# A change to a kernel

A Trainium2 kernel in raw Bass. Each change is traced through the code before it is run; then its result is given, and at the end why.

## The inputs

From the reference program:

~~~python
kernel_name = 'mk_adaln_d1_jaxref_r8_68e664'
_drawn_inputs = setup_inputs
def setup_inputs(seed: int=0):
    np.random.seed(seed)
    _w = jnp.asarray
    def _L0_attn_setup():
        import jax, jax.numpy as jnp
        import numpy as np
        N_HEADS = 16
        HIDDEN = 128
        HEAD_DIM = 64
        BSZ = 4
        SEQ = 128
        SCALE = HEAD_DIM ** (-0.5)
        key = jax.random.key(seed)
        k_x, k_q, k_k, k_v, k_o = jax.random.split(key, 5)
        s = HIDDEN ** (-0.5)
        return {'x': jax.random.normal(k_x, (BSZ, SEQ, HIDDEN), dtype=jnp.float32), 'wq': jax.random.normal(k_q, (N_HEADS * HEAD_DIM, HIDDEN), dtype=jnp.float32) * s, 'wk': jax.random.normal(k_k, (N_HEADS * HEAD_DIM, HIDDEN), dtype=jnp.float32) * s, 'wv': jax.random.normal(k_v, (N_HEADS * HEAD_DIM, HIDDEN), dtype=jnp.float32) * s, 'wo': jax.random.normal(k_o, (HIDDEN, N_HEADS * HEAD_DIM), dtype=jnp.float32) * s}
    _L0_attn_in = _L0_attn_setup()
    def _L0_ffn_setup():
        import jax, jax.numpy as jnp
        import numpy as np
        NUM_EXPERTS = 8
        TOP_K = 2
        ROUTE_SCALE = 1.0
        DIM = 128
        HID = 128
        B, S = (2, 512)
        key = jax.random.key(seed)
        ks = jax.random.split(key, 9)
        sc = 0.05
        return {'x': jax.random.normal(ks[0], (B, S, DIM), dtype=jnp.float32), 'gate_w': jax.random.normal(ks[1], (NUM_EXPERTS, DIM), dtype=jnp.float32) * sc, 'w1': jax.random.normal(ks[2], (NUM_EXPERTS, HID, DIM), dtype=jnp.float32) * sc, 'w2': jax.random.normal(ks[3], (NUM_EXPERTS, DIM, HID), dtype=jnp.float32) * sc, 'w3': jax.random.normal(ks[4], (NUM_EXPERTS, HID, DIM), dtype=jnp.float32) * sc, 'sw1': jax.random.normal(ks[5], (HID, DIM), dtype=jnp.float32) * sc, 'sw2': jax.random.normal(ks[6], (DIM, HID), dtype=jnp.float32) * sc, 'sw3': jax.random.normal(ks[7], (HID, DIM), dtype=jnp.float32) * sc, 'expert_bias': jnp.zeros((NUM_EXPERTS,), dtype=jnp.float32)}
    _L0_ffn_in = _L0_ffn_setup()
    _L0_c = _w((lambda *s: np.random.randn(*s).astype(np.float32) * 0.05)(1, 128))
    _L0_wmod = _w((lambda *s: np.random.randn(*s).astype(np.float32) * 0.05)(128, 6 * 128) * 128 ** (-0.5))
    _d = {'L0_attn_x': _L0_attn_in['x'], 'L0_attn_wq': _L0_attn_in['wq'], 'L0_attn_wk': _L0_attn_in['wk'], 'L0_attn_wv': _L0_attn_in['wv'], 'L0_attn_wo': _L0_attn_in['wo'], 'L0_ffn_gate_w': _L0_ffn_in['gate_w'], 'L0_ffn_w1': _L0_ffn_in['w1'], 'L0_ffn_w2': _L0_ffn_in['w2'], 'L0_ffn_w3': _L0_ffn_in['w3'], 'L0_ffn_sw1': _L0_ffn_in['sw1'], 'L0_ffn_sw2': _L0_ffn_in['sw2'], 'L0_ffn_sw3': _L0_ffn_in['sw3'], 'L0_ffn_expert_bias': _L0_ffn_in['expert_bias'], 'L0_c': _L0_c, 'L0_wmod': _L0_wmod}
    _x0 = _d['L0_attn_x']
    _d['L0_attn_x'] = jax.random.normal(jax.random.fold_in(jax.random.key(seed), 1), (1, 2048, 128), dtype=_x0.dtype)
    del _x0
    return _d
def setup_inputs(seed=0):
    import zlib
    import numpy as np
    out = dict(_drawn_inputs(seed))
    spreads = {'L0_ffn_expert_bias': (0.0, 0.8)}
    factors = {'L0_ffn_gate_w': 6.704,
     'L0_ffn_w1': 5.904,
     'L0_ffn_w2': 5.826,
     'L0_ffn_w3': 5.79,
     'L0_ffn_sw1': 8.0,
     'L0_ffn_sw2': 8.0,
     'L0_ffn_sw3': 8.0}
    for name, (base, spread) in spreads.items():
        noise = np.random.default_rng([zlib.crc32(name.encode()), seed]).standard_normal(out[name].shape)
        drawn = base * np.exp(spread * noise) if base else spread * noise
        out[name] = jnp.asarray(drawn.astype(out[name].dtype))
    for name, factor in factors.items():
        out[name] = (out[name] * factor).astype(out[name].dtype)
    return out
~~~

## The kernel

This version passes the check below. Parts that the changes do not touch are left out, as marked.

~~~python
from contextlib import ExitStack
import concourse.bass as bass
from concourse import mybir
F32 = mybir.dt.float32
F32R = mybir.dt.float32r
ALU = mybir.AluOpType
ACT = mybir.ActivationFunctionType
AX = mybir.AxisListType
P = 128
TOKENS, DIM = 2048, 128
HEADS, HEAD_DIM = 16, 64
BLOCKS = TOKENS // P
CHUNKS = HEADS
POSITIONS = P * CHUNKS
HALF = POSITIONS // 2
BANK = 512
TILES = CHUNKS
PAIRS = TILES // 2
UNITS = 2 * HEADS
EXPERTS, HID = 8, 128
SCALE = HEAD_DIM ** -0.5
EPS = 1e-5
PROBS = 8
PV_BANK, JOB_BANK, PEAK_BANK = 4, 5, 6
# ... lines 25 to 37 stand in the diff
READY_BLOCKS = 12
PROJECTIONS = [("q", 0), ("k", 0), ("k", 1), ("q", 1), ("v", 0), ("v", 1)]
def key_tile(kt):
    return kt // 8, kt % 8 // 2, kt % 2
def chunk_of(kt):
    half, pair, odd = key_tile(kt)
    return half * 8 + pair * 2 + odd
def side_jobs(half, sums=True, project=True, pairs=True, early=True, last_unit=False):
    places = [[] for _ in range(4 * PAIRS)]
    for place, (kind, i) in LONG_JOBS[half].items():
        if sums if kind in ("sum", "out") else pairs if kind == "shift" else project:
            places[place].append((kind, i))
    if pairs:
        for i in range(EARLY_PAIRS, PEAK_PAIRS):
            places[2 * (i - EARLY_PAIRS) + 1].append(("pair", i))
    if early:
        for i in range(EARLY_PAIRS):
            places[2 * (PEAK_PAIRS - EARLY_PAIRS + i) + 1].append(("pair", i))
    if project:
# ... lines 57 to 63 stand in the diff
            places[place].append(job)
    return [places[4 * step:4 * step + 4] for step in range(PAIRS)]
def build(nc, x, wq, wk, wv, wo, gate_w, w1, w2, w3, sw1, sw2, sw3, expert_bias, cond, wmod, out):
    with ExitStack() as ctx:
        def sb(name, shape, dt=F32):
            return ctx.enter_context(nc.sbuf_tensor(name, shape, dt))
        def sem(name):
            return ctx.enter_context(nc.semaphore(name))
# ... lines 72 to 82 left out
        k_hi = sb("k_hi", [P, 2, HALF], F32R)
        k_swap_hi = sb("k_swap_hi", [P, 2, HALF], F32R)
        d_hi = sb("d_hi", [P, 2, HALF], F32R)
# ... lines 86 to 92 stand in the diff
        minus_col = sb("minus_col", [P, 1])
        v_sb = sb("v_sb", [P, 2, CHUNKS * HEAD_DIM])
        probs = sb("probs", [P, PROBS, HALF])
# ... lines 96 to 102 stand in the diff
        ident = sb("ident", [P, P])
        ones = sb("ones", [P, P])
        eps = sb("eps", [P, 1])
# ... lines 106 to 120 left out
        earlier = sb("earlier", [P, EXPERTS, EXPERTS])
        ps = ctx.enter_context(nc.psum_tensor("ps", [P, 8, BANK], F32))
# ... lines 123 to 127 left out
        first_loaded = sem("first_loaded")
        x_loaded, cond_loaded, wmod_loaded = sem("x_loaded"), sem("cond_loaded"), sem("wmod_loaded")
        w_loaded = {n: sem(n + "_loaded") for n in ("wq", "wk", "wv", "wo", "ffn", "small")}
        consts, minus_ready, shifts_zero = sem("consts"), sem("minus_ready"), sem("shifts_zero")
        cond_exp, mod_ready, mod_psum = sem("cond_exp"), sem("mod_ready"), sem("mod_psum")
        ln_step, std_ready = sem("ln_step"), sem("std_ready")
        normed, normed_pool = sem("normed"), sem("normed_pool")
        folded = sem("folded")
        first_turned = sem("first_turned")
        turned = sem("turned")
        kept = sem("kept")
        warm, shift_ln_ready = sem("warm"), sem("shift_ln_ready")
        dve_chain = sem("dve_chain")
        head_copied = sem("head_copied")
        job_full, job_free = sem("job_full"), sem("job_free")
# ... lines 143 to 155 stand in the diff
        PROLOGUE_JOBS = len(PROJECTIONS) + 1
        def jobs_at(t):
            return PROLOGUE_JOBS if isinstance(t, int) and t == 0 else t * (2 * JOBS_PER_HEAD) + (PROLOGUE_JOBS - 1)
        class Job:
            def __init__(self, earlier, bank=JOB_BANK):
                self.earlier, self.full = earlier, earlier + 1
                self.ps = ps[:, bank, :]
        class Tail:
            def __init__(self, n):
                self.n, self.full = n, n + 1
                self.bank = PEAK_BANK + n % 2 if n < TAIL_PAIRED else PEAK_BANK + 1
                self.earlier = n - 1 if n < TAIL_PAIRED else n
# ... lines 168 to 178 stand in the diff
                for half in (0, 1):
                    final_head = last and p == 1
                    plan = side_jobs(half, sums=not (first and p == 0 and half == 0), project=not final_head,
# ... lines 182 to 192 stand in the diff
                                         for s in plan for pl in s for kind, _ in pl)
        LAST_SUM = Job(LAST_JOBS, PEAK_BANK + 1)
        TAIL = [("turn", 0), ("turn", 1), ("turn", 2), ("logits", 0), ("weights", 0), ("weights", 1), ("weights", 2),
# ... lines 196 to 237 left out
        def layernorm_apply(eng, src, dst, blocks):
            for b in blocks:
                eng.tensor_scalar(dst[:, b, :], src[:, b, :], mean_var[:, b, 0:1], rstd[:, b:b + 1],
                                  ALU.subtract, ALU.mult).then_inc(normed, 1)
# ... lines 242 to 264 left out
        weights_ready = sem("weights_ready")
        select_ready = sem("select_ready")
        bcast, bcast_kept = sem("bcast"), sem("bcast_kept")
        weighted_ready = sem("weighted_ready")
        ups, silued, inner_ready, inner_w_ready = sem("ups"), sem("silued"), sem("inner_ready"), sem("inner_w_ready")
        downs, out_ready = sem("downs"), sem("out_ready")
# ... lines 271 to 277 left out
        def spread(pe, m):
# ... lines 279 to 281 left out
            if e == 0:
                pe.wait_ge(tail_free, tail("weights", g).full)
# ... lines 284 to 290 left out
        def keep_spread(act, m):
# ... lines 292 to 298 left out
            act.copy(token_weight[n % 4], ps[:, n % 2, :]).then_inc(bcast_kept, 1)
        def weigh_tokens(pool, m):
# ... lines 301 to 307 left out
            pool.tensor_tensor(weighted[m % 2], hT[:, g * BANK:(g + 1) * BANK], token_weight[n % 4],
                               ALU.mult).then_inc(weighted_ready, 1)
        def ffn_pe(pe, tail_job, project):
# ... lines 311 to 322 left out
            for m in range(ITEMS):
# ... lines 324 to 330 left out
                if m == 0:
                    pe.wait_ge(o_copied, UNITS)
                if m == 1:
                    pe.wait_ge(job_free, LAST_JOBS)
                    pe.wait_ge(mid_ready, HEADS - 1)
# ... lines 336 to 342 stand in the diff
                    tail_job(*LATE_AFTER[m])
            down(ITEMS - 1)
        def gating_act(act, kind, i):
            job = tail(kind, i)
            act.wait_ge(tail_full, job.full)
            cols = slice(i * BANK, (i + 1) * BANK)
# ... lines 349 to 351 left out
            if kind == "logits":
                blocks = gating_blocks(i)
                act.activation(gate_exp[:, blocks[0]:blocks[-1] + 1, :],
                               job.ps[:, 0:len(blocks) * EXPERTS].rearrange("p (b e) -> p b e", e=EXPERTS), ACT.Exp,
                               scale=-1.0).then_inc(tail_free, 1)
            if kind == "weights":
                act.copy(weightT[:, cols], job.ps[0:LOW_ROW + EXPERTS, :]).then_inc(tail_free, 1)
# ... lines 359 to 374 left out
        def gate(dve, link, i):
            dve.wait_ge(tail_free, tail("logits", i).full)
# ... lines 377 to 394 left out
            dve.tensor_tensor(weight_nat[:, at, LOW_ROW:LOW_ROW + EXPERTS], gate_den[:, at], weight_hi[:, at, :],
                              ALU.subtract).then_inc(weights_ready, 1)
        def ffn_dve(dve, link):
# ... lines 398 to 404 left out
            for m in range(ITEMS):
# ... lines 406 to 409 left out
                if e == EXPERTS:
                    dve.tensor_tensor(inner_w[m % 2], silu_sb[m % 2], banks(m)[1], ALU.mult).then_inc(inner_ready, 1)
                    dve.wait_ge(inner_ready, m + 1)
                    dve.engine_nop().then_inc(inner_w_ready, 1)
                else:
                    dve.tensor_tensor(inner[m % 2], silu_sb[m % 2], banks(m)[1], ALU.mult).then_inc(inner_ready, 1)
                    dve.wait_ge(inner_ready, m + 1)
                    dve.tensor_tensor(inner_w[m % 2], inner[m % 2], token_weight[routed(m) % 4],
                                      ALU.mult).then_inc(inner_w_ready, 1)
                if m == LATE_STATS:
                    dve.wait_ge(mid_ready, HEADS)
# ... lines 421 to 429 left out
        def ffn_store(sp):
            for g in range(GROUPS):
                sp.wait_ge(out_ready, g + 1)
                sp.dma_start(out[0, g * BANK:(g + 1) * BANK, :].rearrange("(b p) d -> p b d", p=P),
                             x_out[g % 2].rearrange("p (b d) -> p b d", d=DIM)).then_inc(stored[g % 2], 16)
            for n in (0, 1):
                sp.wait_ge(stored[n], 16 * (GROUPS // 2))
        @block.sync
        def _(sp):
            sp.dma_start(x_in[:, 0, :], x[0, 0:P, :]).then_inc(first_loaded, 16)
            sp.dma_start(wmod_nat[:, 0:768], wmod).then_inc(wmod_loaded, 16)
# ... lines 441 to 444 left out
            sp.dma_start(x_in[:, 1:16, :], x[0, P:2048, :].rearrange("(b p) d -> p b d", p=P)).then_inc(x_loaded, 16)
            sp.dma_start(wv_nat.rearrange("p (b d) -> p b d", d=DIM),
                         wv.rearrange("(b p) d -> p b d", p=P)).then_inc(w_loaded["wv"], 16)
            sp.dma_start(wo_nat, wo.rearrange("h (c d) -> h c d", d=P)).then_inc(w_loaded["wo"], 16)
            sp.dma_start(gate_nat[:, :], gate_w).then_inc(w_loaded["small"], 16)
            sp.dma_start(bias_row[:, :], expert_bias.rearrange("(a e) -> a e", a=1)).then_inc(w_loaded["small"], 16)
            def send_shift(job, target_half):
                sp.wait_ge(job_free, job.full)
# ... lines 453 to 457 left out
            def swap(parity, i, src, dst, signal):
                cols = slice(i * BANK, (i + 1) * BANK)
                for at, to in ((HEAD_DIM, 0), (0, HEAD_DIM)):
                    sp.dma_start(dst[to:to + HEAD_DIM, parity, cols].bitcast(F32),
                                 src[at:at + HEAD_DIM, parity, cols].bitcast(F32)).then_inc(signal, 16)
# ... lines 463 to 471 stand in the diff
            sp.dma_start(w3_nat, w3.rearrange("e f d -> f e d")).then_inc(w_loaded["ffn"], 16)
            sp.dma_start(w2_nat, w2.rearrange("e d f -> d e f")).then_inc(w_loaded["ffn"], 16)
            sp.dma_start(sw1_nat, sw1).then_inc(w_loaded["ffn"], 16)
# ... lines 475 to 482 stand in the diff
                local = 0
                for p, half, head, unit, plan in units(t):
                    for places in plan:
                        for jobs in places:
                            for kind, i in jobs:
# ... lines 488 to 499 stand in the diff
            act.dma_start(cond_c[:, 0:1], cond.rearrange("a d -> d a")).then_inc(cond_loaded, 16)
            act.wait_ge(consts, 4)
# ... lines 502 to 504 left out
            act.activation(cond_c[:, 1:2], cond_c[:, 0:1], ACT.Exp, scale=-1.0).then_inc(cond_exp, 1)
# ... lines 506 to 521 left out
            def side(job, kind, i, parity):
                cols = slice(i * BANK, (i + 1) * BANK)
                if kind in ("q", "k"):
                    act.wait_ge(job_full, job.full)
                    act.copy((q_hi if kind == "q" else k_hi)[:, parity, cols], job.ps).then_inc(hi_ready, 1)
                    if kind == "k":
                        act.copy(k_raw[:, P + i * BANK:P + (i + 1) * BANK], job.ps).then_inc(raw_ready, 1)
# ... lines 529 to 546 stand in the diff
                if (kind, i) == ("pair", 0):
                    for n in range(len(FIRST_SETUP), len(FIRST_SETUP + SECOND_SETUP)):
                        keep_setup(n)
                    layernorm_root(act, range(1, BLOCKS), 2)
                    act.wait_ge(shift_ln_ready, 1)
                    for b in range(1, POOL_FROM):
                        act.activation(x_mid[:, b, :], x_in[:, b, :], ACT.Identity, scale=rstd[:, b:b + 1],
# ... lines 554 to 556 left out
                    act.activation(wo_nat, wo_nat, ACT.Copy, scale=mod[:, 2:3]).then_inc(folded, 1)
                    act.wait_ge(w_loaded["ffn"], 96)
                    act.activation(w2_nat, w2_nat, ACT.Copy, scale=mod[:, 5:6]).then_inc(folded, 1)
                    act.activation(sw2_nat, sw2_nat, ACT.Copy, scale=mod[:, 5:6]).then_inc(folded, 1)
                    act.activation(std[:, 0:1], eps[:, :], ACT.Exp)
                if kind == "pair":
                    for n in setup_after.get(i, []):
                        keep_setup(n)
                if kind == "v" and i == 0:
                    act.wait_ge(kept, len(SETUP))
# ... lines 567 to 576 stand in the diff
                    if half == 0 and not last_head:
                        copy_head(head + 1)
                    for step, places in enumerate(plan):
                        for place, jobs in enumerate(places):
                            if place < 2:
                                kt = 2 * step + place
                                act.wait_ge(scored, unit * TILES + (kt + 1))
                                if not (first and kt < PROBS):
                                    old = kt - PROBS
                                    if kt % 2 == 0:
                                        act.wait_ge(pv_done, unit * PAIRS + (old // 2 + 1))
                                    act.wait_ge(added, unit * (TILES - 1) + (adds(old % TILES)
                                                - (TILES - 1 if old < 0 else 0)))
                                act.activation(probs[:, kt % PROBS, :],
                                               ps[:, 2 * place:2 * place + 2, :].rearrange("p a b -> p (a b)"),
                                               ACT.Exp, scale=SCALE).then_inc(exped, 1)
# ... lines 593 to 611 stand in the diff
            keep_spread(act, 1)
            ffn_act(act)
        @block.gpsimd
        def _(pool):
            pool.memset(ident[:, :], 0.0).then_inc(consts, 1)
            pool.memset(ones[:, :], 1.0).then_inc(consts, 1)
# ... lines 618 to 622 left out
            pool.memset(earlier[:, :, :], 0.0).then_inc(consts, 1)
            pool.wait_ge(consts, 5)
            for e in range(1, EXPERTS):
                pool.memset(earlier[:, e, 0:e], 1.0).then_inc(consts, 1)
            pool.wait_ge(shift_ln_ready, 1)
            for b in range(POOL_FROM, BLOCKS):
                pool.tensor_scalar(x_mid[:, b, :], x_in[:, b, :], mean_var[:, b, 0:1], rstd[:, b:b + 1],
                                   ALU.subtract, ALU.mult).then_inc(normed_pool, 1)
            def add_tile(unit, half, kt):
                pool.wait_ge(exped, unit * TILES + (kt + 1))
                total = acc[:, half, :]
                if kt > 1:
                    pool.wait_ge(added, unit * (TILES - 1) + (kt - 1))
                pool.tensor_tensor(total, total if kt > 1 else probs[:, 0, :], probs[:, kt % PROBS, :],
                                   ALU.add).then_inc(added, 1)
            def body(t):
# ... lines 639 to 645 stand in the diff
        def _(dve):
            links = [0]
            def link(ins):
                links[0] += 1
                ins.then_inc(dve_chain, 1)
                dve.wait_ge(dve_chain, links[0])
# ... lines 652 to 654 left out
            dve.tensor_tensor(cond_c[:, 1:2], cond_c[:, 0:1], cond_c[:, 3:4], ALU.mult).then_inc(mod_psum, 1)
# ... lines 656 to 664 left out
            dve.tensor_scalar(h_head[:, :], ps[:, 4, 0:P], mod[:, 1:2], mod[:, 0:1],
                              ALU.mult, ALU.add).then_inc(head_copied, 1)
            gates = mod[:, 2:6:3]
            link(dve.tensor_scalar(mod_t[:, 0, :], gates, 0.0, None, ALU.is_ge))
            link(dve.tensor_scalar(mod_t[:, 1, :], mod_t[:, 0, :], 2.0, -1.0, ALU.mult, ALU.add))
            link(dve.tensor_tensor(mod_t[:, 2, :], mod_t[:, 1, :], gates, ALU.mult))
            link(dve.tensor_scalar(mod_t[:, 3, :], mod_t[:, 2, :], 0.25, None, ALU.max))
            dve.tensor_tensor(gates, mod_t[:, 3, :], mod_t[:, 1, :], ALU.mult).then_inc(mod_ready, 1)
            dve.wait_ge(consts, 3)
            link(dve.tensor_tensor(minus_col[:, :], ident[:, 0:1], ident[:, HEAD_DIM:HEAD_DIM + 1], ALU.add))
            dve.tensor_scalar(minus[:, :], minus_col[:, 0:1].broadcast_to([P, P]), -1.0, None,
                              ALU.mult).then_inc(minus_ready, 1)
            dve.tensor_scalar(k_raw[:, 0:P], ones[:, :], 0.0, None, ALU.mult)
            dve.tensor_scalar(shifts[:, :, :].rearrange("p a b -> p (a b)"),
                              ones[:, 0:1].broadcast_to([P, 2 * BANK]), 0.0, None, ALU.mult).then_inc(shifts_zero, 1)
            def low_q(job, i, parity, casts):
                cols = slice(i * BANK, (i + 1) * BANK)
                dve.wait_ge(hi_ready, casts)
                dve.tensor_tensor(q_lo[:, parity, cols], job.ps, q_hi[:, parity, cols],
# ... lines 684 to 696 stand in the diff
                                  ALU.max).then_inc(peak_free, 1)
                if i == PEAK_PAIRS - 1:
# ... lines 699 to 701 left out
            def keep_shift(job, target_unit, target_half):
                dve.wait_ge(job_full, job.full)
                if not (isinstance(target_unit, int) and target_unit < 2):
                    dve.wait_ge(shift_ready, target_unit * 32 - 32)
                dve.tensor_copy(shift_sb[:, target_half, :], job.ps[0:8, 0:P]).then_inc(job_free, 1)
            def invert(part, job):
                n = BANK // INVERSES
# ... lines 709 to 721 stand in the diff
                dve.tensor_tensor(x_mid[:, at, :], job.ps[:, 0:DIM][:, None, :], x_in[:, at, :],
                                  ALU.add).then_inc(mid_ready, 1)
            jobs = 0
            for kind, i in PROLOGUE:
                if (kind, i) == ("pair", 0):
# ... lines 727 to 729 left out
                    link(dve.tensor_tensor(shift_ln[:, :], mean_var[:, :, 0], rstd[:, :], ALU.mult))
                    dve.tensor_scalar(shift_ln[:, :], shift_ln[:, :], -1.0, None, ALU.mult).then_inc(shift_ln_ready, 1)
                if kind == "pair":
                    pair(i % PEAK_PAIRS, i, i // PEAK_PAIRS, PEAK_BANK - i % 2 * 2)
                if kind == "q":
                    low_q(Job(jobs, PROLOGUE_BANKS[jobs]), i, 0, PROJECTIONS.index((kind, i)) + 1)
# ... lines 736 to 742 stand in the diff
            def body(t):
                local = 0
                for p, half, head, unit, plan in units(t):
                    last_unit = isinstance(t, int) and t == END_T and p == 1 and half == 1
                    if last_unit:
                        dve.wait_ge(mid_ready, READY_BLOCKS)
                        layernorm_stats(dve, link, x_mid, range(READY_BLOCKS))
                        layernorm_rstd(dve, link, range(READY_BLOCKS), 3)
                        layernorm_apply(dve, x_mid, x_in, range(READY_BLOCKS))
                        make_select(dve)
                        link(dve.memset(weight_nat, 0.0))
                    for places in plan:
                        for jobs in places:
                            for kind, i in jobs:
                                job = Job(jobs_at(t) + local)
                                if kind == "pair":
                                    target = unit + (1 if i >= EARLY_PAIRS else 2)
                                    pair(i, target * PEAK_PAIRS + i, target, PEAK_BANK)
                                if kind == "low q":
                                    low_q(Job(jobs_at(t) + (local - 1)), i, 1 - p,
                                          head * CASTS + (CASTS + PROJECTIONS.index(("q", i)) + 1))
# ... lines 764 to 770 stand in the diff
                                    scale_outputs(Job(jobs_at(t) + (local - 1)), unit, 1 - half)
                                if kind == "out":
                                    add_head(head - 1, job)
                                if kind == "shift":
                                    keep_shift(job, unit + 1, 1 - half)
                                if kind == "logits":
# ... lines 777 to 783 stand in the diff
            add_head(HEADS - 1, LAST_SUM)
            ffn_dve(dve, link)
        @block.tensor
        def _(pe):
# ... lines 788 to 832 left out
                mm = pe.matmul(ps[:, 5, i:i + 1], wmod_nat[:, i * P:(i + 1) * P], cond_c[:, 1:2], start=True, stop=True)
            mm.then_inc(mod_psum, 1)
# ... lines 835 to 841 stand in the diff
                    w = wqT if kind == "q" else wkT
                    for k in range(4):
                        at = i * BANK + k * P
# ... lines 845 to 849 left out
            def pair(i, pairs_earlier, target_head, target_parity, target_half, bank, banks_used=1):
# ... lines 851 to 859 left out
                cols = slice(stretch % 2 * BANK, (stretch % 2 + 1) * BANK)
# ... lines 861 to 865 left out
            def turn_shift(job, target_unit, head_before):
                pe.wait_ge(job_free, job.earlier)
# ... lines 868 to 871 left out
            def tail_job(kind, i):
                job = tail(kind, i)
                if job.n == 0:
                    pe.wait_ge(peak_free, UNITS * PEAK_PAIRS)
                if job.earlier > 0:
                    pe.wait_ge(tail_free, job.earlier)
# ... lines 878 to 892 left out
            def scores(p, half, head, unit, kt):
                slot = 2 * (kt % 2)
                chunks, k, odd = key_tile(kt)
                cols = slice(chunks * BANK + k * P, chunks * BANK + (k + 1) * P)
# ... lines 897 to 901 left out
                if not (first and kt < 2):
                    pe.wait_ge(exped, unit * TILES + (kt - 1))
                if kt == 0 and half == 0:
                    pe.wait_ge(swapped_d, head * D_SWAPS + D_SWAPS)
# ... lines 906 to 914 left out
                if kt < 2:
                    if kt == 0:
                        pe.wait_ge(shift_ready, unit * 32 + 32)
# ... lines 918 to 921 left out
            def weigh(p, unit, kt):
                if kt == 0 and not (isinstance(unit, int) and unit == 0):
                    pe.wait_ge(o_copied, unit)
                pe.wait_ge(exped, unit * TILES + (kt + 1))
# ... lines 926 to 932 left out
            def sum_unit(job, unit_done, half_done):
                pe.wait_ge(job_free, job.earlier)
                pe.wait_ge(added, unit_done * (TILES - 1) + (TILES - 1))
                for b in range(2):
                    at = slice(HEAD_DIM * b, HEAD_DIM * (b + 1))
                    mm = pe.matmul(job.ps[at, :], ones[:, 0:HEAD_DIM], acc[:, half_done, b * BANK:(b + 1) * BANK],
                                   start=True, stop=True, tile_position=(0, HEAD_DIM * b))
# ... lines 940 to 946 stand in the diff
                                       start=(half == 0 and k == 0), stop=(half == 1 and k == 3))
                mm.then_inc(out_full, 1)
            jobs = 0
            for kind, i in PROLOGUE:
# ... lines 951 to 961 left out
                job = Job(jobs, PROLOGUE_BANKS[jobs]) if kind in COUNTED else None
                if kind in ("q", "k", "v"):
                    side(job, kind, i, 1)
                if kind == "shift":
                    turn_shift(job, 0, None)
# ... lines 967 to 973 stand in the diff
            pe.wait_ge(job_free, PROLOGUE_JOBS)
            def body(t):
                local = 0
                for p, half, head, unit, plan in units(t):
                    first = isinstance(t, int) and t == 0 and p == 0 and half == 0
                    for step, places in enumerate(plan):
                        for place, jobs in enumerate(places):
                            if place < 2:
                                scores(p, half, head, unit, 2 * step + place)
                            elif step > 0:
                                weigh(p, unit, 2 * (step - 1) + place - 2)
                            elif not first:
                                weigh(p if half else 1 - p, unit - 1, TILES - 4 + place)
                            for kind, i in jobs:
                                job = Job(jobs_at(t) + local)
                                if kind in ("q", "k", "v"):
                                    side(job, kind, i, head + 2)
                                if kind == "pair" and i >= EARLY_PAIRS:
                                    pair(i, (unit + 1) * PEAK_PAIRS + i, head + half, p if half == 0 else 1 - p,
                                         1 - half, PEAK_BANK)
                                if kind == "pair" and i < EARLY_PAIRS:
                                    pair(i, (unit + 2) * PEAK_PAIRS + i, head + 1, 1 - p, half, PEAK_BANK)
                                if kind == "sum":
                                    sum_unit(job, unit - 1, 1 - half)
                                if kind == "out":
                                    project(head - 1, job)
                                if kind == "shift":
                                    turn_shift(job, unit + 1, head if half == 0 and not first else None)
# ... lines 1002 to 1008 stand in the diff
                tail_job(kind, i)
            spread(pe, 0)
            spread(pe, 1)
            pe.wait_ge(tail_free, TAIL_PAIRED)
            sum_unit(LAST_SUM, UNITS - 1, 1)
            ffn_pe(pe, tail_job, project)
# ... lines 1015 to 1017 left out
def kernel(**inputs):
# ... lines 1019 to 1024 left out
    for name in _INS:
        a = _np.ascontiguousarray(inputs[name])
        arrays[f"in_{name}_dram"] = a
        args.append(nc.dram_tensor(f"in_{name}_dram", a.shape, _mybir.dt.from_np(a.dtype), kind="ExternalInput").ap())
    for i, (shape, dtype) in enumerate(_OUTS):
        dt = _mybir.dt.from_np(_np.dtype(dtype))
        args.append(nc.dram_tensor(f"out_{i}_dram", shape, dt, kind="ExternalOutput").ap())
# ... lines 1032 to 1035 left out
~~~

## The check

Each version is built for the chip and then run in the instruction-level simulator with its race detector on. The run must end, and the outputs must be finite and agree with the reference within bounds. A version can fail by a data race, a semaphore race, a deadlock, NaN or inf, wrong values, a read of memory that it has not written, or a refusal by the build. The simulator fills memory that was never written with NaN and refuses most reads of bytes that still belong to an earlier tile. The race detector takes semaphore waits and drains, with what follows from them, as order. Queue order serves between TensorE's matmuls and transposes, except in the row-tile case below; on another engine it does not order a compute instruction's write after an earlier compute instruction's read, whatever the distance. It also counts as data races, when nothing orders them, two engines on one PSUM bank and 32-partition quadrant, reads included; two matmuls from different row tiles of one tiling mode into one bank and quadrant; and two Pool instructions in which different Q7 cores both read or both write the same 16 partitions, the cores being counted from each operand's start partition. A wait on an engine's compute instruction covers its earlier compute instructions. Most reads of SBUF or PSUM bytes last written under another tensor's name are refused, padding included.

## Change 1, to the kernel above

~~~diff
--- before.py
+++ after.py
@@ -25,13 +25,18 @@
 PEAK_PAIRS, STRETCHES = 16, 4
 EARLY_PAIRS = 4
 LONG_JOBS = (
-    {3: ("q", 0), 7: ("k", 0), 11: ("k", 1), 14: ("sum", 0), 23: ("out", 0), 25: ("shift", 0)},
-    {3: ("q", 1), 7: ("v", 0), 11: ("v", 1), 14: ("sum", 0), 25: ("shift", 0)},
+    {3: ("q", 0), 6: ("sum", 0), 15: ("k", 0), 19: ("k", 1), 23: ("out", 0), 25: ("shift", 0)},
+    {3: ("q", 1), 7: ("v", 0), 10: ("sum", 0), 23: ("v", 1), 25: ("shift", 0)},
 )
-LOW_PLACES = ({4: ("low q", 0), 8: ("step k", 0), 10: ("low k", 0), 12: ("step k", 1), 16: ("low k", 1)},
-              {4: ("low q", 1)})
+LOW_PLACES = (
+    {4: ("low q", 0), 16: ("step k", 0), 17: ("low k", 0), 20: ("step k", 1), 21: ("low k", 1)},
+    {4: ("low q", 1)},
+)
 INVERSES = 4
-SCALE_PLACES = {14: ("inv", 0), 15: ("inv", 1), 17: ("inv", 2), 18: ("inv", 3), 19: ("scale", 0)}
+SCALE_PLACES = (
+    {7: ("inv", 0), 8: ("inv", 1), 10: ("inv", 2), 11: ("inv", 3), 12: ("scale", 0)},
+    {10: ("inv", 0), 11: ("inv", 1), 14: ("inv", 2), 16: ("inv", 3), 17: ("scale", 0)},
+)
 COUNTED = ("q", "k", "v", "sum", "shift")
 JOBS_PER_HEAD = 10
 LAST_UNIT_JOBS = {8: ("turn", 0), 9: ("turn", 1), 10: ("turn", 2), 11: ("logits", 0)}
@@ -57,7 +62,7 @@
         for place, job in LOW_PLACES[half].items():
             places[place].append(job)
     if sums:
-        for place, job in SCALE_PLACES.items():
+        for place, job in SCALE_PLACES[half].items():
             places[place].append(job)
     if last_unit:
         for place, job in LAST_UNIT_JOBS.items():
@@ -86,7 +91,6 @@
         d_lo = sb("d_lo", [P, 2, HALF], F32R)
         d_swap_hi = sb("d_swap_hi", [P, 2, HALF], F32R)
         d_swap_lo = sb("d_swap_lo", [P, 2, HALF], F32R)
-        d_raw = sb("d_raw", [P, 2, BANK])
         k_raw = sb("k_raw", [P, P + HALF])
         shifts = sb("shifts", [P, 2, BANK], F32R)
         minus = sb("minus", [P, P], F32R)
@@ -96,7 +100,6 @@
         acc = sb("acc", [P, 2, HALF])
         oT = sb("oT", [P, 2, BANK])
         o_raw = sb("o_raw", [P, BANK])
-        inv_sum = sb("inv_sum", [P, BANK])
         w1T = sb("w1T", [P, EXPERTS + 1, HID])
         w3T = sb("w3T", [P, EXPERTS + 1, HID])
         w2T = sb("w2T", [P, EXPERTS + 1, DIM])
@@ -143,13 +146,13 @@
         peak_full, peak_free = sem("peak_full"), sem("peak_free")
         tail_full, tail_free = sem("tail_full"), sem("tail_free")
         hi_ready = sem("hi_ready")
-        raw_ready, d_hi_ready, d_lo_ready = sem("raw_ready"), sem("d_hi_ready"), sem("d_lo_ready")
+        raw_ready, step_ready, d_hi_ready = sem("raw_ready"), sem("step_ready"), sem("d_hi_ready")
         swapped_hi, swapped_d = sem("swapped_hi"), sem("swapped_d")
         peak_ready = sem("peak_ready")
         shift_ready = sem("shift_ready")
         scored, exped, pv_done, o_copied = sem("scored"), sem("exped"), sem("pv_done"), sem("o_copied")
         added = sem("added")
-        part_inverted, scaled = sem("part_inverted"), sem("scaled")
+        part_inverted = sem("part_inverted")
         out_full, mid_ready = sem("out_full"), sem("mid_ready")
         stored = [sem("stored0"), sem("stored1")]
         block = ctx.enter_context(nc.Block())
@@ -168,11 +171,9 @@
                 self.ps = ps[:, self.bank, :]
         def adds(kt):
             return max(1, kt)
-        def pairs_of_heads(eng, body):
-            body(0)
-            with eng.Fori(1, HEADS // 2 - 1) as t:
+        def pairs_of_heads(body):
+            for t in range(HEADS // 2):
                 body(t)
-            body(HEADS // 2 - 1)
         def units(t):
             first, last = (isinstance(t, int) and t == 0), (isinstance(t, int) and t == HEADS // 2 - 1)
             for p in (0, 1):
@@ -182,11 +183,10 @@
                                      pairs=not (final_head and half == 1), early=not final_head,
                                      last_unit=final_head and half == 1)
                     yield p, half, t * 2 + p, t * 4 + (2 * p + half), plan
-        PROLOGUE = PROJECTIONS[:3] + [("pair", i) for i in range(8)] + [("low k", 0), ("low k", 1)] \
-            + PROJECTIONS[3:4] \
+        PROLOGUE = PROJECTIONS[:3] + [("low k", 0), ("low k", 1)] + [("pair", i) for i in range(8)] + PROJECTIONS[3:4] \
             + [("pair", i) for i in range(8, PEAK_PAIRS)] + [("shift", 0)] + PROJECTIONS[4:] \
             + [("pair", i) for i in range(PEAK_PAIRS, PEAK_PAIRS + EARLY_PAIRS)]
-        PROLOGUE_BANKS = (6, 7, 3, 3, 3, 3, 3)
+        PROLOGUE_BANKS = (6, 4, 5, 3, 3, 3, 3)
         CASTS, SWAPS, D_SWAPS = 4, 64, 128
         END_T = HEADS // 2 - 1
         LAST_JOBS = jobs_at(END_T) + sum(kind in COUNTED for _, _, _, _, plan in units(END_T)
@@ -336,7 +336,7 @@
                 pe.matmul(banks(m)[0], w1T[:, e, :], rhs, start=True, stop=True)
                 pe.matmul(banks(m)[1], w3T[:, e, :], rhs, start=True, stop=True).then_inc(ups, 1)
                 if m == 1:
-                    project(HEADS - 1, LAST_SUM)
+                    project(HEADS - 1, Job(LAST_SUM.full, PEAK_BANK + 1))
                 if m >= 1:
                     down(m - 1)
                 if m in LATE_AFTER:
@@ -463,9 +463,11 @@
             def swap_hi(casts, i, parity):
                 sp.wait_ge(hi_ready, casts)
                 swap(parity, i, k_hi, k_swap_hi, swapped_hi)
-            def swap_d(ready, signal, i, parity, src, dst):
-                sp.wait_ge(signal, ready)
-                swap(parity, i, src, dst, swapped_d)
+            def swap_d(steps, job, i, parity):
+                sp.wait_ge(d_hi_ready, steps)
+                swap(parity, i, d_hi, d_swap_hi, swapped_d)
+                sp.wait_ge(job_free, job.full)
+                swap(parity, i, d_lo, d_swap_lo, swapped_d)
             for i in (0, 1):
                 swap_hi(2 + i, i, 0)
             sp.dma_start(w1_nat, w1.rearrange("e f d -> f e d")).then_inc(w_loaded["ffn"], 16)
@@ -475,8 +477,7 @@
             sp.dma_start(sw3_nat, sw3).then_inc(w_loaded["ffn"], 16)
             sp.dma_start(sw2_nat, sw2).then_inc(w_loaded["ffn"], 16)
             for i in (0, 1):
-                swap_d(i + 1, d_hi_ready, i, 0, d_hi, d_swap_hi)
-                swap_d(i + 1, d_lo_ready, i, 0, d_lo, d_swap_lo)
+                swap_d(i + 1, Job(1 + i), i, 0)
             sp.wait_ge(shifts_zero, 1)
             send_shift(Job(4), 0)
             def body(t):
@@ -488,12 +489,11 @@
                                 if kind == "k":
                                     swap_hi(head * CASTS + (CASTS + 2 + i), i, 1 - p)
                                 if kind == "low k":
-                                    swap_d(head * 2 + (3 + i), d_hi_ready, i, 1 - p, d_hi, d_swap_hi)
-                                    swap_d(head * 2 + (3 + i), d_lo_ready, i, 1 - p, d_lo, d_swap_lo)
+                                    swap_d(head * 2 + (3 + i), Job(jobs_at(t) + (local - 1)), i, 1 - p)
                                 if kind == "shift":
                                     send_shift(Job(jobs_at(t) + local), 1 - half)
                                 local += kind in COUNTED
-            pairs_of_heads(sp, body)
+            pairs_of_heads(body)
             ffn_store(sp)
         @block.scalar
         def _(act):
@@ -529,18 +529,19 @@
                 if kind == "v":
                     act.wait_ge(job_full, job.full)
                     act.copy(v_sb[:, parity, cols], job.ps).then_inc(job_free, 1)
-            def round_step(job, i, parity):
-                act.wait_ge(job_free, job.full)
-                act.copy(d_hi[:, parity, i * BANK:(i + 1) * BANK], d_raw[:, i, :]).then_inc(d_hi_ready, 1)
+            def round_step(job, i, parity, steps):
+                act.wait_ge(step_ready, steps)
+                act.copy(d_hi[:, parity, i * BANK:(i + 1) * BANK], job.ps).then_inc(d_hi_ready, 1)
             def copy_head(head):
                 if isinstance(head, int):
                     act.copy(h_head[:, :], hT[:, head * P:(head + 1) * P]).then_inc(head_copied, 1)
                 else:
                     act.copy(h_head[:, :], hT[:, bass.ds(head * P, P)]).then_inc(head_copied, 1)
-            def copy_pv(unit_done):
+            sums = []
+            def copy_pv(unit_done, sum_before):
                 act.wait_ge(pv_done, PAIRS * unit_done)
-                if not (isinstance(unit_done, int) and unit_done == 1):
-                    act.wait_ge(scaled, unit_done - 1)
+                if sum_before is not None:
+                    act.wait_ge(job_free, sum_before)
                 act.copy(o_raw[:, :], ps[:, PV_BANK, :]).then_inc(o_copied, 1)
             jobs = 0
             for kind, i in PROLOGUE:
@@ -567,10 +568,10 @@
                 if kind in COUNTED:
                     side(Job(jobs, PROLOGUE_BANKS[jobs]), kind, i, 0)
                 if kind == "low k":
-                    round_step(Job(1 + i), i, 0)
+                    round_step(Job(1 + i, PROLOGUE_BANKS[1 + i]), i, 0, i + 1)
                 jobs += kind in COUNTED
             def body(t):
-                local, k_jobs = 0, {}
+                local = 0
                 for p, half, head, unit, plan in units(t):
                     first = isinstance(t, int) and t == 0 and p == 0 and half == 0
                     last_head = isinstance(t, int) and t == END_T and p == 1
@@ -593,19 +594,19 @@
                             for kind, i in jobs:
                                 if kind in COUNTED:
                                     side(Job(jobs_at(t) + local), kind, i, 1 - p)
-                                if kind == "k":
-                                    k_jobs[i] = Job(jobs_at(t) + local)
                                 if kind == "low k":
-                                    round_step(k_jobs[i], i, 1 - p)
+                                    round_step(Job(jobs_at(t) + (local - 1)), i, 1 - p, head * 2 + (3 + i))
+                                if kind == "sum":
+                                    sums.append(jobs_at(t) + local + 1)
                                 if kind in ("turn", "logits"):
                                     gating_act(act, kind, i)
                                 local += kind in COUNTED
                         if step == 0 and not first:
-                            copy_pv(unit)
+                            copy_pv(unit, sums[-1] if sums else None)
                         if step == 1 and last_head and half == 1:
                             layernorm_root(act, range(READY_BLOCKS), 3)
-            pairs_of_heads(act, body)
-            copy_pv(UNITS)
+            pairs_of_heads(body)
+            copy_pv(UNITS, sums[-1])
             for kind, i in EPILOGUE:
                 gating_act(act, kind, i)
             keep_spread(act, 0)
@@ -639,7 +640,7 @@
                 for p, half, head, unit, plan in units(t):
                     for kt in range(1, TILES):
                         add_tile(unit, half, kt)
-            pairs_of_heads(pool, body)
+            pairs_of_heads(body)
             for m in range(ITEMS):
                 weigh_tokens(pool, m)
         @block.vector
@@ -684,13 +685,13 @@
                                   ALU.subtract).then_inc(job_free, 1)
             def step_k(job, i, copies):
                 dve.wait_ge(raw_ready, copies)
-                dve.tensor_tensor(d_raw[:, i, :], job.ps, k_raw[:, i * BANK:(i + 1) * BANK],
-                                  ALU.subtract).then_inc(job_free, 1)
-            def low_k(i, parity, steps):
+                dve.tensor_tensor(job.ps, job.ps, k_raw[:, i * BANK:(i + 1) * BANK],
+                                  ALU.subtract).then_inc(step_ready, 1)
+            def low_k(job, i, parity, steps):
                 cols = slice(i * BANK, (i + 1) * BANK)
                 dve.wait_ge(d_hi_ready, steps)
-                dve.tensor_tensor(d_lo[:, parity, cols], d_raw[:, i, :], d_hi[:, parity, cols],
-                                  ALU.subtract).then_inc(d_lo_ready, 1)
+                dve.tensor_tensor(d_lo[:, parity, cols], job.ps, d_hi[:, parity, cols],
+                                  ALU.subtract).then_inc(job_free, 1)
             def pair(i, pairs_earlier, target_unit, bank):
                 dve.wait_ge(peak_full, pairs_earlier + 1)
                 dve.tensor_reduce(peak_parts[:, :, i // STRETCHES, i % STRETCHES], ps[:, bank:bank + 2, :], AX.X,
@@ -709,13 +710,11 @@
                 cols = slice(part * n, (part + 1) * n)
                 if part == 0:
                     dve.wait_ge(job_full, job.full)
-                dve.reciprocal(inv_sum[:, cols], job.ps[:, cols]).then_inc(
-                    job_free if part == INVERSES - 1 else part_inverted, 1)
+                dve.reciprocal(job.ps[:, cols], job.ps[:, cols]).then_inc(part_inverted, 1)
             def scale_outputs(job, unit_done, half_done):
-                dve.wait_ge(part_inverted, unit_done * (INVERSES - 1))
-                dve.wait_ge(job_free, job.full)
+                dve.wait_ge(part_inverted, unit_done * INVERSES)
                 dve.wait_ge(o_copied, unit_done)
-                dve.tensor_tensor(oT[:, half_done, :], o_raw[:, :], inv_sum[:, :], ALU.mult).then_inc(scaled, 1)
+                dve.tensor_tensor(oT[:, half_done, :], o_raw[:, :], job.ps, ALU.mult).then_inc(job_free, 1)
             def add_head(head, job):
                 at = slice(head, head + 1) if isinstance(head, int) else bass.ds(head, 1)
                 dve.wait_ge(out_full, head + 1)
@@ -736,7 +735,7 @@
                 if kind == "k":
                     step_k(Job(jobs, PROLOGUE_BANKS[jobs]), i, i + 1)
                 if kind == "low k":
-                    low_k(i, 0, i + 1)
+                    low_k(Job(1 + i, PROLOGUE_BANKS[1 + i]), i, 0, i + 1)
                 if kind == "shift":
                     keep_shift(Job(jobs, PROLOGUE_BANKS[jobs]), 0, 0)
                 jobs += kind in COUNTED
@@ -764,7 +763,7 @@
                                 if kind == "step k":
                                     step_k(Job(jobs_at(t) + (local - 1)), i, head * 2 + (3 + i))
                                 if kind == "low k":
-                                    low_k(i, 1 - p, head * 2 + (3 + i))
+                                    low_k(Job(jobs_at(t) + (local - 1)), i, 1 - p, head * 2 + (3 + i))
                                 if kind == "inv":
                                     invert(i, Job(jobs_at(t) + (local - 1)))
                                 if kind == "scale":
@@ -777,7 +776,7 @@
                                     dve.wait_ge(consts, 5 + EXPERTS - 1)
                                     gate(dve, link, 0)
                                 local += kind in COUNTED
-            pairs_of_heads(dve, body)
+            pairs_of_heads(body)
             for part in range(INVERSES):
                 invert(part, LAST_SUM)
             scale_outputs(LAST_SUM, UNITS, 1)
@@ -835,7 +834,8 @@
             turn_weights(2)
             turn_weights(3)
             def side(job, kind, i, heads_copied):
-                pe.wait_ge(job_free, job.earlier)
+                if job.earlier >= len(set(PROLOGUE_BANKS)) - 1:
+                    pe.wait_ge(job_free, job.earlier)
                 if kind in ("q", "k"):
                     if kind == "q" and i == 0:
                         pe.wait_ge(head_copied, heads_copied)
@@ -940,7 +940,6 @@
                 mm.then_inc(job_full, 1)
             def project(head, job):
                 pe.wait_ge(job_free, job.earlier)
-                pe.wait_ge(scaled, head * 2 + 2)
                 for half in range(2):
                     for k in range(4):
                         mm = pe.matmul(job.ps[:, 0:DIM], oT[:, half, k * P:(k + 1) * P], wo2[:, 4 * half + k, :],
@@ -967,7 +966,9 @@
                 jobs += kind in COUNTED
                 if kind == "pair":
                     if i == 0:
-                        pe.wait_ge(job_free, 2)
+                        pe.wait_ge(job_free, 1)
+                    if i == 1:
+                        pe.wait_ge(job_free, 3)
                     pair(i % PEAK_PAIRS, i, 0, 0, i // PEAK_PAIRS, PEAK_BANK - i % 2 * 2, 2)
                     for n in setup_after.get(i, []):
                         turn_weights(n)
@@ -1002,7 +1003,7 @@
                                 if kind in ("turn", "logits"):
                                     tail_job(kind, i)
                                 local += kind in COUNTED
-            pairs_of_heads(pe, body)
+            pairs_of_heads(body)
             for kt in (TILES - 2, TILES - 1):
                 weigh(1, UNITS - 1, kt)
             for kind, i in EPILOGUE:
~~~

### Trace

1. The diff by hunk.
 - `LONG_JOBS`, `LOW_PLACES`, `SCALE_PLACES`: places move, and scale places become per half.
 - `d_raw`, `inv_sum`: buffers removed. `d_lo_ready`, `scaled`: semaphores removed. `step_ready`: added.
 - `pairs_of_heads`: the `Fori` becomes a Python loop, and every call loses its engine argument.
 - `PROLOGUE`: the low k jobs move before the pairs. `PROLOGUE_BANKS` becomes (6,4,5,3,3,3,3).
 - Last project: takes `Job(LAST_SUM.full, PEAK_BANK + 1)`.
 - SP `swap_d`: waits `d_hi_ready`, then `job_free`.
 - ACT `round_step` and `copy_pv`: new waits, and a `sums` list.
 - DVE `step_k`, `invert`: now work in place in the job's PSUM bank; `low_k`, `scale_outputs` read that bank.
 - PE `side`: skips the wait while `job.earlier` < 3. `project` loses `scaled`. Prologue pairs 0 and 1 wait `job_free` 1 and 3.

2. Job numbers. Half 0 counts q, sum, k0, k1, shift; half 1 counts q, v0, sum, v1, shift: ten per head. The first unit omits its sum, so t=0 has 19: 7+19 = 26, and `jobs_at(1)` = 20+6 = 26. These agree. `local - 1` at places 16/17 is k0 (place 15) and at 20/21 is k1 (19), since nothing counted falls between. Inv and scale at 7..12 follow sum at 6, before k0 at 15. In half 1 they follow sum at 10 and end at 17, before v1 at 23. At place 10 the sum is appended before inv 0. Every index names the intended job.

3. Is the in-place key step ordered? ACT copies k to `k_hi` and `k_raw`. DVE waits `raw_ready`, which covers both ACT reads, then writes `job.ps` and increments `step_ready`. ACT waits `step_ready`, reads the bank and increments `d_hi_ready`. DVE waits that, reads the bank and increments `job_free`. PE's next writer waits `job.earlier`. Bank 5 is therefore never touched by two engines at once. Each DVE instruction has one PSUM tensor input, and the output is 4-byte fp32, which the Trainium skill's PSUM page allows VectorE to write.

4. Is the prologue ordered? Jobs 0, 1, 2 have earlier = 0, 1, 2, below len({6,4,5,3}) − 1 = 3, so none waits. Bank 4 held the first transposed block, read by the `h_head` instruction; PE waits `head_copied` at q0, ahead of k0 and k1. Bank 5 held the modulation sums; the printed `h_head` read of `mod` comes after them, but the instructions evacuating them are left out. Pair 0 writes banks 6,7 after `job_free` 1 (q0). Pair 1 writes 4,5 after 3 (both low k). DVE issues low_q, low_k 0, low_k 1 in that order, so counts 1, 2, 3 each have one meaning. Job 3 uses bank 3 after `job_free` 3. The banks of `turn_weights` are not printed.

5. Can the prologue deadlock? ACT runs q0, k0, k1, round 0, round 1, then pair 0's work. DVE runs low_q, step 0, step 1, low 0, low 1, then pair 0. PE has issued all three projections before pair 0 asks for anything. Each wait has its producer ahead of any wait on PE's pairs.

6. What did the dropped `job_free` wait also order? DVE writes zeros with `dve.tensor_scalar(k_raw[:, 0:P], ones[:, :], 0.0, None, ALU.mult)`, and that instruction has no increment. `step_k` for k0 reads `k_raw[:, 0:512]`, those 128 columns included. Before, PE's k0 waited `job_free` 1 from `low_q`, later on DVE than the zeroing, so PE to ACT to `raw_ready` carried the order. Now k0 skips that wait. `shifts_zero` is waited only on SP, after the swaps. No printed semaphore chain replaces it, unless one of PE lines 845-849 does.

7. How serious is that? Between the write and the read stand the `shifts` write, `low_q`, and waits on `hi_ready` and `raw_ready` that need matmuls and ACT copies. The skill's VectorE page measured a same-engine read after write stale for consecutive operations, and says one intervening DVE operation removes it; here two intervene. The stated check denies queue order to a write after an earlier read; this is a read after a write at a distance. The values are right in practice; whether the detector asks for a semaphore edge here stays open. It is the one live suspicion.

8. Does the body deadlock, middle unit? PE's sum at place 6 waits for Pool's 15 adds of the previous unit, whose exps all precede it and whose scores PE already issued. DVE inv at 7 follows. Scale at 12 waits `o_copied` = unit: ACT's copy after step 0, needing PE's weigh at places 2, 3. PE's k0 at 15 waits that scale. ACT's low k at 17 needs DVE's step at 16. PE's k1 at 19 needs DVE's low at 17, whose ACT side needs PE's work only up to place 17. No cycle.

9. Is `o_raw` or `oT` overwritten early? `copy_pv(unit, sums[-1])` waits the full count of the last sum. At unit 2 that is the sum of unit 0, issued in unit 1, whose scale read the earlier `o_raw`; `job_free` now follows that scale. At unit 1 the list is empty and nothing was copied before. `project` at place 23 waits `job_free` through k1, past both scales. `add_head` waits `out_full` before DVE reaches the next `oT` write. `part_inverted` reaches 4 per sum, and the wait is `unit_done * 4`; the last is 128 for 32 sums.

10. Moved reads. `k_raw` for the next head: ACT's round of k1 has already waited `step_ready`, after DVE's read. Early pairs begin at place 25, past k1 at 19; their `hi_ready` waits are not printed, but the cast order q0, k0, k1, q1 is unchanged. v1 at 23 is covered by shift's wait at 25. `swap_d` reads `d_lo` after `job_free` of its own k job.

11. The end. `LAST_SUM` uses bank 7. `scale_outputs` increments `job_free` to `LAST_SUM.full`, and project waits exactly that before writing bank 7. `copy_pv(UNITS, sums[-1])` waits the final counted job. In the last unit, inv 0 and 1 lie among the turn and logits jobs; inv 0 waits on the sum at place 10, which PE can issue, and the gate at 11 follows PE and ACT at 11. No circular wait appears.

12. Unrolling makes every `t` an int, so the comparison in `side` and the list in `copy_pv` are ordinary integers. All five call sites are changed. No use of a removed name remains in the printed lines.

13. Weighing. The new PSUM ownership chain is closed by `step_ready`, `d_hi_ready` and `job_free`; the riskiest new access, project over bank 7, is closed by `pe.wait_ge(job_free, job.earlier)` with `LAST_SUM.full`. The remaining danger is the `k_raw` zero columns of step 6, a possible data race rather than a certain one. A pass is the likelier forecast.

Verdict before the run: it passes the check (chance of passing: 66 in 100).

### Result

The version failed with a data race.

~~~text
RaceCondition: Single-core race (core 0)
READ(k_raw) without proper synchronization with prior op WRITE(k_raw) which is DVE instruction #18, but this READ is only synchronized with DVE instructions through #16.
Prior Instruction I-4503 : DVE TensorScalarPtr out=[dt.float32@k_raw_set:[[1152, 128], [1, 128]]] in=[dt.float32@ones_set:[[128, 128], [1, 128]], 0] op0=AluOpType.mult reverse0=False op1=AluOpType.bypass reverse1=False apply_transpose=False is_tensor_scalar_addr=False is_scalar_tensor_tensor=False is_tensor_tensor_scan=False negate_second_output=False 
Current Instruction I-4508 : DVE TensorTensor wait:S[raw_ready]>=1 out=[dt.float32@ps_set+2048:[[4096, 128], [1, 512]]] in=[dt.float32@ps_set+2048:[[4096, 128], [1, 512]], dt.float32@k_raw_set:[[1152, 128], [1, 512]]] op=AluOpType.subtract  update:S[step_ready]++1
~~~

## Trying a fix

Step 6 found this: I-4503, DVE #18, is the zeroing of `k_raw[:, 0:P]`; I-4508, the first `step_k`, waits only `raw_ready` 1. Coverage through #16 likely ends at the linked `minus_col`. A repair must make DVE wait past the zeroing; `shifts_zero` follows it.

~~~diff
--- before.py
+++ after.py
@@ -679,4 +679,5 @@
             dve.tensor_scalar(shifts[:, :, :].rearrange("p a b -> p (a b)"),
                               ones[:, 0:1].broadcast_to([P, 2 * BANK]), 0.0, None, ALU.mult).then_inc(shifts_zero, 1)
+            dve.wait_ge(shifts_zero, 1)
             def low_q(job, i, parity, casts):
                 cols = slice(i * BANK, (i + 1) * BANK)
~~~

The wait on `shifts_zero` covers DVE's earlier instructions, so the zeroing is complete before any `step_k` reads `k_raw`. Its producer stands just ahead on DVE, so it cannot deadlock, and no count changes. What remains is a second fault behind the first: the run stopped in the prologue, and the left-out setup lines may use bank 4 or 5, while the unrolled body is still untested. A pass is more likely than not. Chance of passing: 77 in 100.

The patched version passed the check.

The run confirms that a DVE wait on `shifts_zero` orders the zeroing before `step_k`, and that the bank 4 and 5 trouble the forecast feared, a guess at left-out lines, did not show; the patched version was not run on a chip. It cures the fault. It also waits for the `shifts` write, which `step_k` does not read. No part of the change is undone.

## Why change 1 failed

The check's rule decides: between compute instructions off TensorE, only waits and drains, with what follows from them, give order; queue order serves between TensorE's matmuls and transposes, except in the row-tile case. Before the change, `side` protected the read by its unconditional `pe.wait_ge(job_free, job.earlier)`.

On a chip harm is unlikely (not run): step 7 gives the measurement and the two operations between. The skill's VectorE page adds that AWS's compiler also asks for a semaphore here.

The trace in hindsight. Step 6 found the pair and the lost chain: "Now k0 skips that wait." Step 7 then set it aside: "whether the detector asks for a semaphore edge here stays open." It relied on the check's sentence about a write after an earlier read and treated a read after a write as unsettled.

The rule above settles it, and the message bears it out: the read counts as ordered only through DVE #16, although the zeroing, #18, is earlier on the same queue. The increments that follow the zeroing, `shifts_zero` and `job_free` from `low_q`, would cover it, but no printed wait on either leads to the first `step_k`. The patched version adds one such wait.

Step 13 called it "a possible data race rather than a certain one". That is false: no schedule supplies an edge that the program lacks. Step 7's chip reasoning, two intervening operations, agrees with the skill page but does not decide the check.

To carry over. When a change drops or guards a cross-engine wait, list the writes on the far engine that the wait also covered. Check that each later reader, even one on the same VectorE queue, is still ordered after its write by a semaphore wait or a drain, directly or through other engines, because this checker does not accept VectorE program order for a read after a write.
